# Regrouping of PSUM banks for the weight transposes and output products, halved first-layer transposes, and block-0 centring moved from GpSimd to VectorE and ScalarE

A Trainium2 kernel in raw Bass, reviewed for correctness before it was run.

## The reference

~~~python
import numpy as np
import jax
import jax.numpy as jnp
def _softmax(x, axis=-1):
    return jax.nn.softmax(x, axis=axis)
def _gelu(x):
    return jax.nn.gelu(x, approximate=True)
def _silu(x):
    return jax.nn.silu(x)
def _sigmoid(x):
    return jax.nn.sigmoid(x)
def _layernorm(x, axis=-1, eps=1e-05):
    m = jnp.mean(x, axis=axis, keepdims=True)
    v = jnp.var(x, axis=axis, keepdims=True)
    return (x - m) / jnp.sqrt(v + eps)
def _scatter_add(tgt, idx, src, axis=0):
    return tgt.at[idx].add(src)
def _segment_sum(src, seg, n):
    return jax.ops.segment_sum(src, seg, n)
kernel_name = 'mk_gnn_preln_d2_gnn_r32_da72ae'
def setup_inputs(seed: int=0):
    np.random.seed(seed)
    _w = jnp.asarray
    def _rec_inputs():
        import jax
        import jax.numpy as jnp
        _gk = jax.random.key(seed)
        x = -0.0002928 + 1 * jax.random.normal(jax.random.fold_in(_gk, 1), (256, 512), jnp.float32)
        src = jax.random.randint(jax.random.fold_in(_gk, 2), (8192,), 0, 256, jnp.int32)
        dst = jax.random.randint(jax.random.fold_in(_gk, 3), (8192,), 0, 256, jnp.int32)
        _o = jnp.argsort(dst, stable=True)
        src = src[_o]
        dst = dst[_o]
        return (x, src, dst)
    x, src, dst = _rec_inputs()
    def _L0_gnn_setup():
        import jax, jax.numpy as jnp
        import numpy as np
        N = 256
        D = 512
        E = 8192
        STEPS = 3
        key = jax.random.key(seed)
        k1, k2, k3 = jax.random.split(key, 3)
        x = jax.random.normal(k1, (N, D), dtype=jnp.float32)
        edge_index = jax.random.randint(k2, (2, E), 0, N, dtype=jnp.int32)
        W = jax.random.normal(k3, (D, D), dtype=jnp.float32) / np.sqrt(D)
        b = jnp.zeros((D,), dtype=jnp.float32)
        diffusion_weights = jnp.ones((STEPS + 1,), dtype=jnp.float32) / (STEPS + 1)
        return {'x': x, 'edge_index': edge_index, 'W': W, 'b': b, 'diffusion_weights': diffusion_weights}
    _L0_gnn_all = _L0_gnn_setup()
    _L0_gnn_in = {k: v for k, v in _L0_gnn_all.items() if k in ('W', 'b', 'diffusion_weights')}
    del _L0_gnn_all
    def _L1_gnn_setup():
        import jax, jax.numpy as jnp
        import numpy as np
        NUM_NODES = 256
        NUM_EDGES = 8192
        IN_C = 512
        OUT_C = 512
        key = jax.random.key(seed)
        k1, k2, k3, k4 = jax.random.split(key, 4)
        x = jax.random.normal(k1, (NUM_NODES, IN_C), dtype=jnp.float32)
        edge_index = jax.random.randint(k2, (2, NUM_EDGES), 0, NUM_NODES, dtype=jnp.int64)
        W = jax.random.normal(k3, (OUT_C, IN_C), dtype=jnp.float32) * (1.0 / np.sqrt(IN_C))
        b = jax.random.normal(k4, (OUT_C,), dtype=jnp.float32) * 0.01
        return {'x': x, 'edge_index': edge_index, 'W': W, 'b': b}
    _L1_gnn_all = _L1_gnn_setup()
    _L1_gnn_in = {k: v for k, v in _L1_gnn_all.items() if k in ('W', 'b')}
    del _L1_gnn_all
    return {'x': x, 'src': src, 'dst': dst, 'L0_gnn_W': _L0_gnn_in['W'], 'L0_gnn_b': _L0_gnn_in['b'], 'L0_gnn_diffusion_weights': _L0_gnn_in['diffusion_weights'], 'L1_gnn_W': _L1_gnn_in['W'], 'L1_gnn_b': _L1_gnn_in['b']}
def reference(x, src, dst, L0_gnn_W, L0_gnn_b, L0_gnn_diffusion_weights, L1_gnn_W, L1_gnn_b):
    import jax
    import jax.numpy as jnp
    def _L0_gnn_ref(x, edge_index, W, b, diffusion_weights):
        import jax, jax.numpy as jnp
        import numpy as np
        N = 256
        D = 512
        E = 8192
        STEPS = 3
        h = x @ W + b
        row, col = (edge_index[0], edge_index[1])
        adj = jnp.zeros((N, N), dtype=h.dtype)
        adj = adj.at[row, col].set(1.0)
        adj = adj.at[col, row].set(1.0)
        adj = adj + jnp.eye(N, dtype=h.dtype)
        row_sum = adj.sum(axis=1, keepdims=True)
        adj = adj / jnp.maximum(row_sum, 1.0)
        out = diffusion_weights[0] * h
        cur = h
        for i in range(STEPS):
            cur = adj @ cur
            out = out + diffusion_weights[i + 1] * cur
        return jax.nn.relu(out)
    def _L1_gnn_ref(x, edge_index, W, b):
        import jax, jax.numpy as jnp
        import numpy as np
        NUM_NODES = 256
        NUM_EDGES = 8192
        IN_C = 512
        OUT_C = 512
        n = x.shape[0]
        loop = jnp.arange(n, dtype=edge_index.dtype)
        rows = jnp.concatenate([edge_index[0], loop])
        cols = jnp.concatenate([edge_index[1], loop])
        adj = jnp.zeros((n, n), dtype=jnp.float32).at[rows, cols].set(1.0)
        deg = adj.sum(axis=1)
        deg_inv_sqrt = jnp.where(deg > 0, jax.lax.rsqrt(jnp.maximum(deg, 1e-30)), 0.0)
        norm = deg_inv_sqrt[:, None] * adj * deg_inv_sqrt[None, :]
        h = x @ W.T + b
        return norm @ h
    edge_index = jnp.stack([src, dst])
    h = jnp.maximum(_layernorm(x, axis=-1), 0.0)
    x = x + _L0_gnn_ref(h, edge_index, L0_gnn_W, L0_gnn_b, L0_gnn_diffusion_weights)
    h = jnp.maximum(_layernorm(x, axis=-1), 0.0)
    x = x + _L1_gnn_ref(h, edge_index, L1_gnn_W, L1_gnn_b)
    return x
_drawn_inputs = setup_inputs
def setup_inputs(seed=0):
    import zlib
    import numpy as np
    out = dict(_drawn_inputs(seed))
    spreads = {'L0_gnn_b': (0.0, 0.1), 'L0_gnn_diffusion_weights': (0.25, 0.6)}
    factors = {'L1_gnn_b': 6.683}
    for name, (base, spread) in spreads.items():
        noise = np.random.default_rng([zlib.crc32(name.encode()), seed]).standard_normal(out[name].shape)
        drawn = base * np.exp(spread * noise) if base else spread * noise
        out[name] = jnp.asarray(drawn.astype(out[name].dtype))
    for name, factor in factors.items():
        out[name] = (out[name] * factor).astype(out[name].dtype)
    return out
~~~

## The kernel before

This version passed the check below.

~~~python
from contextlib import ExitStack
import concourse.bass as bass
from concourse import mybir
F32 = mybir.dt.float32
BF16 = mybir.dt.bfloat16
FP16 = mybir.dt.float16
FP8 = mybir.dt.float8e5
I32 = mybir.dt.int32
U16 = mybir.dt.uint16
ALU = mybir.AluOpType
ACT = mybir.ActivationFunctionType
P = 128
EPS = 1e-5
def gnn_kernel(nc: bass.Bass, x, src, dst, w0, b0, dw, w1, b1, out):
    N, D = x.shape
    E = src.shape[0]
    NB = N // P
    DB = D // P
    CH = E // P
    BATCH = 8
    NBATCH = CH // BATCH
    GROUP_OF = [0, 0, 0, 1, 1, 1, 2, 2]
    NG = GROUP_OF[-1] + 1
    FOLD = 4096.0
    ONE8, FOLD8 = 60.0, 108.0
    ROUND = 1.5 * 2.0 ** 23 * FOLD
    assert NB == 2 and len(GROUP_OF) == NBATCH
    assert max(GROUP_OF.count(g) for g in range(NG)) * BATCH * P < FOLD
    assert GROUP_OF.count(NG - 1) * BATCH * P <= FOLD / 2
    HALF = D // 2
    WARMUP = 40
    SCALE = 256.0
    SA, SB = 8, 16
    TA, TB = 8, 8
    with ExitStack() as ctx:
        def sb(name, shape, dt):
            return ctx.enter_context(nc.sbuf_tensor(name, shape, dt))
        def sem(name):
            return ctx.enter_context(nc.semaphore(name))
        bank = [ctx.enter_context(nc.psum_tensor(f"bank{i}", [P, 512], F32)) for i in range(8)]
        count_ps = [bank[0], bank[1], bank[0]]
        h0T_ps = [bank[2], bank[3]]
        h_ps = [bank[4], bank[5]]
        sym_ps = [bank[6], bank[7]]
        m2_ps = [bank[6], bank[7]]
        m3_ps = [bank[0], bank[1]]
        small_ps = bank[7]
        z0_ps = bank[6]
        z1_ps = [bank[0], bank[1]]
        w1T_ps = [bank[2], bank[3]]
        g_ps = [bank[4], bank[5], bank[6], bank[7]]
        o_ps = [[bank[0], bank[1]], [bank[2], bank[3]]]
        idx = sb("idx", [P, 2, CH], I32)
        x_sb = sb("x_sb", [P, NB, D], F32)
        w0_sb = sb("w0_sb", [P, DB, D], F32)
        w1_sb = sb("w1_sb", [P, DB, D], F32)
        b0_row = sb("b0_row", [P, D], F32)
        b1_row = sb("b1_row", [P, D], F32)
        dw_sb = sb("dw_sb", [P, 4], F32)
        iota_lo = sb("iota_lo", [P, SB], U16)
        iota_hi = sb("iota_hi", [P, SA, 2], U16)
        ident = sb("ident", [P, P], F32)
        ident_bf = sb("ident_bf", [P, P], BF16)
        eye = sb("eye", [P, NB, N], BF16)
        ones = sb("ones", [P, 1], BF16)
        eps = sb("eps", [P, 1], F32)
        field = sb("field", [P, 4, CH, 2], U16)
        parity = sb("parity", [P, 2, CH, 2], U16)
        upper = sb("upper", [P, CH, 2], BF16)
        byte_s = sb("byte_s", [P, CH, 2], BF16)
        shift_d = sb("shift_d", [P, CH, 2], BF16)
        byte_d = sb("byte_d", [P, CH, 2], BF16)
        hi_s = sb("hi_s", [P, CH, SA, 2], BF16)
        lo_s = sb("lo_s", [P, CH, SB], BF16)
        lov_s = sb("lov_s", [P, CH, SB], BF16)
        hi_d = sb("hi_d", [P, CH, TA, 2], BF16)
        lo_d = sb("lo_d", [P, CH, TB], BF16)
        lov_d = sb("lov_d", [P, CH, TB], BF16)
        hot_s = sb("hot_s", [P, CH, N // 2], U16)
        hot_d = sb("hot_d", [P, CH, P // 2], U16)
        rounded = sb("rounded", [P, NG, N], F32)
        low = sb("low", [P, N], BF16)
        flags = sb("flags", [P, NG - 1, NB, N], BF16)
        prior = flags[:, NG - 2]
        own = sb("own", [P, NB, N], BF16)
        prior_eye = sb("prior_eye", [P, NB, N], BF16)
        total = sb("total", [P, NB, N], BF16)
        absent = sb("absent", [P, NB, N], BF16)
        loop = sb("loop", [P, NB, N], BF16)
        adj = sb("adj", [P, NB, N], BF16)
        rowsum = sb("rowsum", [P, NB], F32)
        deg256 = sb("deg256", [P, NB], F32)
        e256 = sb("e256", [P, NB], F32)
        e_hi = sb("e_hi", [P, NB], FP16)
        e_lo = sb("e_lo", [P, NB], F32)
        einv = sb("einv", [P, NB], F32)
        ea = sb("ea", [P, 2, NB, N], FP16)
        em = sb("em", [P, 2, NB, N], FP16)
        w0deg = sb("w0deg", [P, NB], F32)
        dws = sb("dws", [P, 2], F32)
        diag_w0 = sb("diag_w0", [P, NB, P], F32)
        adj_w1 = sb("adj_w1", [P, NB, N], F32)
        poly_b = sb("poly_b", [P, NB, N], F32)
        poly = sb("poly", [P, NB, N], F32)
        deg = sb("deg", [P, NB], F32)
        droot = sb("droot", [P, NB], F32)
        dinv = sb("dinv", [P, NB], F32)
        dpart = sb("dpart", [P, 3, NB], BF16)
        drest = sb("drest", [P, 2, NB], F32)
        rowsq = sb("rowsq", [P, NB], F32)
        dscale = sb("dscale", [P, NB], F32)
        dscaled = sb("dscaled", [P, NB], F32)
        dbias = sb("dbias", [P, NB], F32)
        igain = sb("igain", [P, NB], F32)
        dout = sb("dout", [P, NB], F32)
        beta = sb("beta", [P, NB], F32)
        scratch = sb("scratch", [P, 5, D], F32)
        negmean = sb("negmean", [P, 2, NB], F32)
        sumsq = sb("sumsq", [P, 2, NB], F32)
        std = sb("std", [P, NB], F32)
        rstd = sb("rstd", [P, NB], F32)
        usum = sb("usum", [P, 1], F32)
        stat1_sb = sb("stat1_sb", [P, 2, 6], F32)
        mv = sb("mv", [P, 2], F32)
        gain = sb("gain", [P, NB], F32)
        h0 = sb("h0", [P, NB, D], F32)
        h0T = sb("h0T", [P, NB, DB, P], F32)
        w1T = sb("w1T", [P, DB, D], F32)
        hw = sb("hw", [P, NB, D], F32)
        xd = sb("xd", [P, NB, D], F32)
        u = sb("u", [P, NB, D], F32)
        centred = sb("centred", [P, NB, D], F32)
        h1 = sb("h1", [P, 2, NB, D], FP16)
        gT = sb("gT", [P, DB, N], F32)
        x1 = sb("x1", [P, NB, D], F32)
        rest = sb("rest", [P, NB, D], F32)
        o_sb = sb("o_sb", [P, NB, D], F32)
        src_in, dst_in, dw_in, b0_in, b1_in = (sem(n) for n in ("src_in", "dst_in", "dw_in", "b0_in", "b1_in"))
        x_in = [sem(f"x_in{m}") for m in range(NB)]
        w0_in = [sem(f"w0_in{k}") for k in range(2)]
        w1_in = sem("w1_in")
        iota_ok, ident_ok, eye_ok, const_ok = (sem(n) for n in ("iota_ok", "ident_ok", "eye_ok", "const_ok"))
        zero_ok, identb_ok = sem("zero_ok"), sem("identb_ok")
        own_low, own_high = sem("own_low"), sem("own_high")
        fields_ok, bytes_ok, halves_ok, lov_ok = (sem(n) for n in ("fields_ok", "bytes_ok", "halves_ok", "lov_ok"))
        parity_ok, act_bytes = sem("parity_ok"), sem("act_bytes")
        hot_ok = sem("hot_ok")
        counted, rounded_ok, decoded, low_ok = (sem(n) for n in ("counted", "rounded_ok", "decoded", "low_ok"))
        negmean0, sumsq0, std0, rstd0, h0_ok = (sem(n) for n in ("negmean0", "sumsq0", "std0", "rstd0", "h0_ok"))
        h0T_done, h0T_ok, w1T_done, w1T_ok = (sem(n) for n in ("h0T_done", "h0T_ok", "w1T_done", "w1T_ok"))
        hw_done, hw_ok = sem("hw_done"), sem("hw_ok")
        sym_done, adj_ok, deg256_ok, e256_ok, ehi_ok, elo_ok = (
            sem(n) for n in ("sym_done", "adj_ok", "deg256_ok", "e256_ok", "ehi_ok", "elo_ok"))
        eahi_act = sem("eahi_act")
        prior_eye_ok, total_ok, absent_ok, loop_ok = (
            sem(n) for n in ("prior_eye_ok", "total_ok", "absent_ok", "loop_ok"))
        eahi_ok, ealo_ok, einv_ok, m2_done, emhi_ok, emlo_ok, m3_done = (
            sem(n) for n in ("eahi_ok", "ealo_ok", "einv_ok", "m2_done", "emhi_ok", "emlo_ok", "m3_done"))
        diag_ok, adjw_ok, polya_ok, polyb_ok, poly_ok, w0deg_ok, dws_ok, xd_ok = (
            sem(n) for n in ("diag_ok", "adjw_ok", "polya_ok", "polyb_ok", "poly_ok", "w0deg_ok", "dws_ok", "xd_ok"))
        deg_done, deg_ok, droot_ok, dinv_ok, dpart_ok, beta_done, beta_ok, dscale_ok, rowsq_ok, dbias_ok, dout_ok = (
            sem(n) for n in ("deg_done", "deg_ok", "droot_ok", "dinv_ok", "dpart_ok", "beta_done", "beta_ok",
                             "dscale_ok", "rowsq_ok", "dbias_ok", "dout_ok"))
        z_done, u_ok, negmean1, sumsq1, stat1, mv1, igain_ok, gain_ok = (
            sem(n) for n in ("z_done", "u_ok", "negmean1", "sumsq1", "stat1", "mv1", "igain_ok", "gain_ok"))
        centred0_ok, centred1_ok = sem("centred0_ok"), sem("centred1_ok")
        h1hi_ok, h1lo_ok, g_done, gT_act, gT_dve = (sem(n) for n in ("h1hi_ok", "h1lo_ok", "g_done", "gT_act", "gT_dve"))
        x1_ok, rest_ok, o_done, o_ok, stored = (sem(n) for n in ("x1_ok", "rest_ok", "o_done", "o_ok", "stored"))
        block = ctx.enter_context(nc.Block())
        @block.sync
        def _(sp):
            sp.dma_start(idx[:, 0, :], src.rearrange("(p c) -> p c", p=P)).then_inc(src_in, 16)
            for m in range(NB):
                sp.dma_start(x_sb[:, m, :], x[m * P:(m + 1) * P, :]).then_inc(x_in[m], 16)
            w0_v = w0.rearrange("(k p) n -> p k n", p=P)
            for k in range(2):
                sp.dma_start(w0_sb[:, 2 * k:2 * k + 2], w0_v[:, 2 * k:2 * k + 2]).then_inc(w0_in[k], 16)
            sp.dma_start(b0_row[:], b0.rearrange("(a d) -> a d", a=1).broadcast_to([P, D])).then_inc(b0_in, 16)
            sp.dma_start(w1_sb[:], w1.rearrange("(k p) n -> p k n", p=P)).then_inc(w1_in, 16)
            sp.dma_start(b1_row[:], b1.rearrange("(a d) -> a d", a=1).broadcast_to([P, D])).then_inc(b1_in, 16)
            for m in range(NB):
                for c in range(2):
                    sp.wait_ge(o_ok, 2 * m + c + 1)
                    sp.dma_start(out[m * P:(m + 1) * P, c * HALF:(c + 1) * HALF],
                                 o_sb[:, m, c * HALF:(c + 1) * HALF]).then_inc(stored, 16)
            sp.wait_ge(stored, 16 * 2 * NB)
        @block.gpsimd
        def _(pool):
            pool.memset(ident_bf[:], 0.0).then_inc(zero_ok, 1)
            pool.wait_ge(zero_ok, 1)
            pool.affine_select(ident_bf[:], ident_bf[:], pattern=[[1, P]], compare_op=ALU.not_equal, fill=1.0,
                               base=0, channel_multiplier=-1).then_inc(identb_ok, 1)
            pool.iota(iota_lo[:], [[1, SB]], base=0, channel_multiplier=0,
                      allow_small_or_imprecise_dtypes=True).then_inc(iota_ok, 1)
            pool.iota(iota_hi[:], [[1, SA], [0, 2]], base=0, channel_multiplier=0,
                      allow_small_or_imprecise_dtypes=True).then_inc(iota_ok, 1)
            pool.memset(ident[:], 0.0).then_inc(zero_ok, 1)
            pool.memset(eye[:], 0.0).then_inc(zero_ok, 1)
            pool.memset(ones[:], 1.0).then_inc(const_ok, 1)
            pool.memset(eps[:], EPS).then_inc(const_ok, 1)
            pool.wait_ge(zero_ok, 3)
            pool.affine_select(ident[:], ident[:], pattern=[[1, P]], compare_op=ALU.not_equal, fill=1.0,
                               base=0, channel_multiplier=-1).then_inc(ident_ok, 1)
            pool.affine_select(eye[:], eye[:], pattern=[[-P, NB], [1, N]], compare_op=ALU.not_equal, fill=1.0,
                               base=0, channel_multiplier=-1).then_inc(eye_ok, 1)
            pool.wait_ge(eye_ok, 1)
            pool.wait_ge(decoded, NG - 1)
            pool.tensor_tensor(prior_eye[:], prior, eye[:], ALU.add).then_inc(prior_eye_ok, 1)
            pool.wait_ge(prior_eye_ok, 1)
            pool.wait_ge(own_low, 1)
            pool.wait_ge(own_high, 1)
            pool.tensor_tensor(total[:], own[:], prior_eye[:], ALU.add).then_inc(total_ok, 1)
            for m in range(NB):
                pool.wait_ge(adjw_ok, m + 1)
                pool.wait_ge(diag_ok, m + 1)
                own_cols = adj_w1[:, m, m * P:(m + 1) * P]
                pool.tensor_tensor(own_cols, own_cols, diag_w0[:, m], ALU.add).then_inc(polya_ok, 1)
            pool.tensor_tensor(rowsq[:], rowsum[:], rowsum[:], ALU.mult).then_inc(rowsq_ok, 1)
            pool.wait_ge(deg_ok, 1)
            pool.tensor_scalar(dscale[:], deg[:], SCALE ** -2, None, ALU.mult).then_inc(dscale_ok, 1)
            pool.wait_ge(rowsq_ok, 1)
            pool.wait_ge(dscale_ok, 1)
            pool.tensor_scalar(dscaled[:], dscale[:], 1.0 / D, None, ALU.mult)
            pool.tensor_tensor(dbias[:], rowsq[:], dscale[:], ALU.mult).then_inc(dbias_ok, 1)
            pool.wait_ge(dbias_ok, 1)
            pool.tensor_scalar(dbias[:], dbias[:], EPS, None, ALU.mult).then_inc(dbias_ok, 1)
            pool.wait_ge(dinv_ok, 1)
            pool.tensor_copy(dpart[:, 0], dinv[:]).then_inc(dpart_ok, 1)
            pool.tensor_scalar(dout[:], dinv[:], 1.0 / SCALE, None, ALU.mult).then_inc(dout_ok, 1)
            pool.wait_ge(dpart_ok, 1)
            pool.tensor_tensor(drest[:, 0], dinv[:], dpart[:, 0], ALU.subtract).then_inc(dpart_ok, 1)
            pool.wait_ge(dpart_ok, 2)
            pool.tensor_copy(dpart[:, 1], drest[:, 0]).then_inc(dpart_ok, 1)
            pool.wait_ge(dpart_ok, 3)
            pool.tensor_tensor(dpart[:, 2], drest[:, 0], dpart[:, 1], ALU.subtract).then_inc(dpart_ok, 1)
            pool.wait_ge(u_ok, 1)
            pool.wait_ge(negmean1, 1)
            for c in range(2):
                half = slice(c * HALF, (c + 1) * HALF)
                pool.tensor_scalar(centred[:, 0, half], u[:, 0, half], negmean[:, 1, 0:1], 0.0, ALU.add,
                                   ALU.max).then_inc(centred0_ok, 1)
        @block.scalar
        def _(act):
            act.dma_start(idx[:, 1, :], dst.rearrange("(p c) -> p c", p=P)).then_inc(dst_in, 16)
            act.dma_start(dw_sb[:], dw.rearrange("(a d) -> a d", a=1).broadcast_to([P, 4])).then_inc(dw_in, 16)
            act.preload_act_table(ACT.Sqrt)
            act.wait_ge(parity_ok, 1)
            act.activation(shift_d[:], parity[:, 1], ACT.Copy, scale=255.0, bias=1.0).then_inc(act_bytes, 1)
            act.activation(byte_s[:], parity[:, 0], ACT.Copy, scale=255.0 * ONE8, bias=ONE8).then_inc(act_bytes, 1)
            def centre0(m):
                act.wait_ge(x_in[m], 16)
                act.activation(scratch[:, m], x_sb[:, m], ACT.Copy, scale=-1.0 / D,
                               accum_out=negmean[:, 0, m:m + 1]).then_inc(negmean0, 1)
                act.wait_ge(negmean0, m + 1)
                act.activation(h0[:, m], x_sb[:, m], ACT.Relu, bias=negmean[:, 0, m:m + 1]).then_inc(h0_ok, 1)
            def deviation0(m):
                act.activation(scratch[:, NB + m], x_sb[:, m], ACT.Square, bias=negmean[:, 0, m:m + 1],
                               accum_out=sumsq[:, 0, m:m + 1]).then_inc(sumsq0, 1)
            def take_h0(m):
                act.wait_ge(h0T_done, m + 1)
                act.activation(h0T[:, m].rearrange("p k n -> p (k n)"), h0T_ps[m][:, :], ACT.Copy).then_inc(h0T_ok, 1)
            centre0(0)
            take_h0(0)
            centre0(1)
            for m in range(NB):
                deviation0(m)
            act.wait_ge(sumsq0, NB)
            act.wait_ge(const_ok, 2)
            act.activation(std[:], sumsq[:, 0], ACT.Sqrt, scale=1.0 / D, bias=eps[:, 0:1]).then_inc(std0, 1)
            take_h0(1)
            def take_w1(k):
                act.wait_ge(w1T_done, k + 1)
                act.activation(w1T[:, k], w1T_ps[k % 2][:, :], ACT.Copy).then_inc(w1T_ok, 1)
            for g in range(NG - 1):
                act.wait_ge(counted, g + 1)
                act.activation(rounded[:, g], count_ps[g][:, 0:N], ACT.Copy, bias=ROUND).then_inc(rounded_ok, 1)
            act.wait_ge(rounded_ok, NG)
            act.activation(own[:, 1], rounded[:, NG - 1], ACT.Copy, bias=-ROUND).then_inc(own_high, 1)
            act.wait_ge(dw_in, 16)
            act.wait_ge(adj_ok, 1)
            act.activation(adj_w1[:, 0], adj[:, 0], ACT.Copy, scale=dw_sb[:, 1:2]).then_inc(adjw_ok, 1)
            act.wait_ge(adj_ok, NB)
            act.activation(w0deg[:], rowsum[:], ACT.Copy, scale=dw_sb[:, 0:1]).then_inc(w0deg_ok, 1)
            act.wait_ge(e256_ok, 1)
            act.activation(ea[:, 0, 1], adj[:, 1], ACT.Copy, scale=e256[:, 1:2]).then_inc(eahi_act, 1)
            act.activation(adj_w1[:, 1], adj[:, 1], ACT.Copy, scale=dw_sb[:, 1:2]).then_inc(adjw_ok, 1)
            def diagonal(m):
                act.activation(diag_w0[:, m], eye[:, m, m * P:(m + 1) * P], ACT.Copy,
                               scale=w0deg[:, m:m + 1]).then_inc(diag_ok, 1)
            act.wait_ge(eye_ok, 1)
            act.wait_ge(w0deg_ok, 1)
            diagonal(0)
            for m in range(NB):
                act.wait_ge(m2_done, m + 1)
                act.wait_ge(einv_ok, 1)
                act.activation(em[:, 0, m], m2_ps[m][:, 0:N], ACT.Copy, scale=einv[:, m:m + 1]).then_inc(emhi_ok, 1)
            diagonal(1)
            act.wait_ge(total_ok, 1)
            act.activation(absent[:], total[:], ACT.Relu, scale=-1.0, bias=1.0).then_inc(absent_ok, 1)
            act.wait_ge(absent_ok, 1)
            act.activation(loop[:], absent[:], ACT.Copy, scale=-1.0, bias=1.0).then_inc(loop_ok, 1)
            act.wait_ge(deg_ok, 1)
            act.activation(droot[:], deg[:], ACT.Sqrt).then_inc(droot_ok, 1)
            for m in range(NB):
                act.activation(xd[:, m], x_sb[:, m], ACT.Copy, scale=rowsum[:, m:m + 1]).then_inc(xd_ok, 1)
            take_w1(0)
            def value(m, c):
                half = slice(c * HALF, (c + 1) * HALF)
                act.wait_ge(gain_ok, m + 1)
                act.wait_ge((centred0_ok, centred1_ok)[m], c + 1)
                act.activation(h1[:, 0, m, half], centred[:, m, half], ACT.Copy,
                               scale=gain[:, m:m + 1]).then_inc(h1hi_ok, 1)
            act.wait_ge(u_ok, 1)
            act.activation(negmean[:, 1, 0:1], usum[:], ACT.Copy, scale=-1.0 / D).then_inc(negmean1, 1)
            act.wait_ge(negmean1, 1)
            act.activation(scratch[:, 2 * NB], u[:, 0], ACT.Square, bias=negmean[:, 1, 0:1],
                           accum_out=sumsq[:, 1, 0:1]).then_inc(sumsq1, 1)
            act.wait_ge(dbias_ok, 2)
            act.wait_ge(sumsq1, 1)
            act.activation(igain[:, 0:1], sumsq[:, 1, 0:1], ACT.Sqrt, scale=dscaled[:, 0:1],
                           bias=dbias[:, 0:1]).then_inc(igain_ok, 1)
            value(0, 0)
            value(0, 1)
            act.wait_ge(mv1, 1)
            act.activation(igain[:, 1:2], mv[:, 1:2], ACT.Sqrt, scale=dscale[:, 1:2],
                           bias=dbias[:, 1:2]).then_inc(igain_ok, 1)
            value(1, 0)
            value(1, 1)
            take_w1(1)
            take_w1(2)
            for c in (0, 2):
                act.wait_ge(g_done, c + 1)
                act.activation(gT[:, c], g_ps[c][:, 0:N], ACT.Copy).then_inc(gT_act, 1)
            take_w1(3)
            for m in range(NB):
                act.activation(x1[:, m], u[:, m], ACT.Copy, scale=einv[:, m:m + 1]).then_inc(x1_ok, 1)
        @block.vector
        def _(dve):
            halves = idx[:].bitcast(U16).rearrange("p s (c t) -> p s c t", t=2)
            def low_half(s):
                return halves[:, s, :, 0:1].broadcast_to([P, CH, 2])
            def field_of(f, s, shift_by, mask):
                return dve.tensor_scalar(field[:, f], low_half(s), shift_by, mask,
                                         ALU.logical_shift_right, ALU.bitwise_and)
            def paired(ap, n):
                return ap.rearrange("p c (a t) -> p c a t", a=1).broadcast_to([P, CH, n, 2])
            def shared(ap, n):
                return ap.rearrange("p (c n) t -> p c n t", c=1).broadcast_to([P, CH, n, 2])
            def in_pairs(ap):
                return ap.rearrange("p c (n t) -> p c n t", t=2)
            dve.wait_ge(src_in, 16)
            dve.tensor_scalar(parity[:, 0], low_half(0), 1, None, ALU.bitwise_and)
            field_of(0, 0, 5, SA - 1)
            field_of(1, 0, 1, SB - 1)
            dve.wait_ge(dst_in, 16)
            dve.tensor_scalar(parity[:, 1], low_half(1), 1, None, ALU.bitwise_and).then_inc(parity_ok, 1)
            field_of(2, 1, 4, TA - 1)
            field_of(3, 1, 1, TB - 1)
            dve.tensor_scalar(upper[:], low_half(1), float(P), FOLD8 - ONE8, ALU.is_ge, ALU.mult).then_inc(fields_ok, 1)
            dve.wait_ge(fields_ok, 1)
            dve.wait_ge(iota_ok, 2)
            lo_table = iota_lo[:].rearrange("p (n t) -> p n t", t=2)
            dve.tensor_tensor(in_pairs(lo_d[:]), shared(lo_table[:, 0:TB // 2], TB // 2),
                              paired(field[:, 3], TB // 2), ALU.is_equal)
            dve.tensor_tensor(in_pairs(lo_s[:]), shared(lo_table, SB // 2),
                              paired(field[:, 1], SB // 2), ALU.is_equal).then_inc(halves_ok, 1)
            dve.wait_ge(act_bytes, 1)
            dve.scalar_tensor_tensor(byte_d[:], upper[:], ONE8, shift_d[:], ALU.add, ALU.mult).then_inc(bytes_ok, 1)
            dve.tensor_tensor(hi_d[:], shared(iota_hi[:], TA), paired(field[:, 2], TA), ALU.is_equal)
            dve.tensor_tensor(hi_s[:], shared(iota_hi[:], SA), paired(field[:, 0], SA), ALU.is_equal)
            dve.wait_ge(halves_ok, 1)
            dve.wait_ge(bytes_ok, 1)
            dve.tensor_tensor(in_pairs(lov_d[:]), in_pairs(lo_d[:]), paired(byte_d[:], TB // 2), ALU.mult)
            dve.wait_ge(act_bytes, 2)
            dve.tensor_tensor(in_pairs(lov_s[:]), in_pairs(lo_s[:]), paired(byte_s[:], SB // 2),
                              ALU.mult).then_inc(lov_ok, 1)
            def expand(hot, hi, lov, na, nb, b):
                c = slice(b * BATCH, (b + 1) * BATCH)
                o = hot[:, c].rearrange("p c (a n t) -> p c a n t", a=na, t=2)
                i0 = hi[:, c].rearrange("p c a (n t) -> p c a n t", n=1).broadcast_to([P, BATCH, na, nb // 2, 2])
                i1 = lov[:, c].rearrange("p c (a n t) -> p c a n t", a=1, t=2).broadcast_to([P, BATCH, na, nb // 2, 2])
                return dve.tensor_tensor(o, i0, i1, ALU.mult)
            def batch(b):
                expand(hot_d, hi_d, lov_d, TA, TB, b)
                expand(hot_s, hi_s, lov_s, SA, SB, b).then_inc(hot_ok, 1)
            def decode(g):
                dve.wait_ge(rounded_ok, g + 1)
                v = count_ps[g][:, 0:N]
                if g == 0:
                    dve.tensor_scalar(flags[:, g, 1], v, FOLD, None, ALU.is_ge)
                    dve.scalar_tensor_tensor(flags[:, g, 0], rounded[:, g], ROUND, v, ALU.subtract,
                                             ALU.not_equal).then_inc(decoded, 1)
                    return
                dve.wait_ge(decoded, g)
                dve.scalar_tensor_tensor(low[:], rounded[:, g], ROUND, v, ALU.subtract,
                                         ALU.not_equal).then_inc(low_ok, 1)
                dve.scalar_tensor_tensor(flags[:, g, 1], v, FOLD, flags[:, g - 1, 1], ALU.is_ge, ALU.max)
                dve.wait_ge(low_ok, g)
                dve.tensor_tensor(flags[:, g, 0], low[:], flags[:, g - 1, 0], ALU.max).then_inc(decoded, 1)
            def take_hw(m):
                dve.wait_ge(b0_in, 16)
                dve.wait_ge(rstd0, 1)
                dve.wait_ge(hw_done, m + 1)
                dve.scalar_tensor_tensor(hw[:, m], h_ps[m][:, :], rstd[:, m:m + 1], b0_row[:], ALU.mult,
                                         ALU.add).then_inc(hw_ok, 1)
            dve.wait_ge(lov_ok, 1)
            for b in range(6):
                batch(b)
            decode(0)
            for b in range(6, NBATCH):
                batch(b)
            decode(1)
            v = count_ps[NG - 1][:, 0:N]
            dve.wait_ge(counted, NG)
            dve.tensor_scalar(rounded[:, NG - 1], v, ROUND, None, ALU.add).then_inc(rounded_ok, 1)
            dve.wait_ge(rounded_ok, NG)
            dve.scalar_tensor_tensor(own[:, 0], rounded[:, NG - 1], ROUND, v, ALU.subtract,
                                     ALU.not_equal).then_inc(own_low, 1)
            dve.wait_ge(std0, 1)
            dve.reciprocal(rstd[:], std[:]).then_inc(rstd0, 1)
            dve.wait_ge(eye_ok, 1)
            for m in range(NB):
                dve.wait_ge(sym_done, m + 1)
                dve.scalar_tensor_tensor(adj[:, m], sym_ps[m][:, 0:N], 1.0, eye[:, m], ALU.min, ALU.add,
                                         accum_out=rowsum[:, m:m + 1]).then_inc(adj_ok, 1)
            dve.wait_ge(adj_ok, NB)
            dve.tensor_scalar(deg256[:], rowsum[:], 1.0, 1.0 / SCALE, ALU.max, ALU.mult).then_inc(deg256_ok, 1)
            dve.wait_ge(deg256_ok, 1)
            dve.reciprocal(e256[:], deg256[:]).then_inc(e256_ok, 1)
            dve.wait_ge(e256_ok, 1)
            dve.tensor_copy(e_hi[:], e256[:]).then_inc(ehi_ok, 1)
            dve.tensor_scalar(ea[:, 0, 0], adj[:, 0], e256[:, 0:1], None, ALU.mult).then_inc(eahi_ok, 1)
            dve.wait_ge(ehi_ok, 1)
            dve.tensor_tensor(e_lo[:], e256[:], e_hi[:], ALU.subtract).then_inc(elo_ok, 1)
            dve.wait_ge(elo_ok, 1)
            for m in range(NB):
                dve.tensor_scalar(ea[:, 1, m], adj[:, m], e_lo[:, m:m + 1], None, ALU.mult).then_inc(ealo_ok, 1)
            dve.tensor_scalar(einv[:], e256[:], 1.0 / SCALE, None, ALU.mult).then_inc(einv_ok, 1)
            dve.wait_ge(dw_in, 16)
            dve.tensor_scalar(dws[:], dw_sb[:, 2:4], 1.0 / SCALE, None, ALU.mult).then_inc(dws_ok, 1)
            take_hw(0)
            for m in range(NB):
                dve.wait_ge(emhi_ok, m + 1)
                dve.wait_ge(einv_ok, 1)
                dve.scalar_tensor_tensor(em[:, 1, m], m2_ps[m][:, 0:N], einv[:, m:m + 1], em[:, 0, m], ALU.mult,
                                         ALU.subtract).then_inc(emlo_ok, 1)
            dve.wait_ge(dws_ok, 1)
            for m in range(NB):
                dve.wait_ge(polya_ok, m + 1)
                dve.scalar_tensor_tensor(poly_b[:, m], m2_ps[m][:, 0:N], dws[:, 0:1], adj_w1[:, m], ALU.mult,
                                         ALU.add).then_inc(polyb_ok, 1)
            for m in range(NB):
                dve.wait_ge(m3_done, m + 1)
                dve.wait_ge(polyb_ok, m + 1)
                dve.scalar_tensor_tensor(poly[:, m], m3_ps[m][:, 0:N], dws[:, 1:2], poly_b[:, m], ALU.mult,
                                         ALU.add).then_inc(poly_ok, 1)
            dve.wait_ge(deg_done, 1)
            dve.tensor_scalar(deg[:], small_ps[:, 0:NB], 1e-30, None, ALU.max).then_inc(deg_ok, 1)
            take_hw(1)
            dve.wait_ge(droot_ok, 1)
            dve.reciprocal(dinv[:], droot[:]).then_inc(dinv_ok, 1)
            def norm_gain1(m):
                dve.wait_ge(igain_ok, m + 1)
                dve.reciprocal(gain[:, m:m + 1], igain[:, m:m + 1]).then_inc(gain_ok, 1)
            def centre(c):
                cols = slice(c * HALF, (c + 1) * HALF)
                dve.wait_ge(mv1, 1)
                dve.tensor_scalar(centred[:, 1, cols], u[:, 1, cols], mv[:, 0:1], 0.0, ALU.subtract,
                                  ALU.max).then_inc(centred1_ok, 1)
            def remainder(m, c):
                cols = slice(c * HALF, (c + 1) * HALF)
                dve.wait_ge(gain_ok, m + 1)
                dve.wait_ge((centred0_ok, centred1_ok)[m], c + 1)
                dve.wait_ge(h1hi_ok, 2 * m + c + 1)
                dve.scalar_tensor_tensor(h1[:, 1, m, cols], centred[:, m, cols], gain[:, m:m + 1], h1[:, 0, m, cols],
                                         ALU.mult, ALU.subtract).then_inc(h1lo_ok, 1)
            dve.wait_ge(z_done, 1)
            dve.wait_ge(xd_ok, 1)
            dve.scalar_tensor_tensor(u[:, 0], z0_ps[:, :], 0.0, xd[:, 0], ALU.max, ALU.add,
                                     accum_out=usum[:]).then_inc(u_ok, 1)
            dve.wait_ge(xd_ok, 2)
            def join(c):
                cols = slice(c * HALF, (c + 1) * HALF)
                dve.wait_ge(z_done, c + 2)
                dve.scalar_tensor_tensor(u[:, 1, cols], z1_ps[c][:, 0:HALF], 0.0, xd[:, 1, cols], ALU.max,
                                         ALU.add).then_inc(u_ok, 1)
            def stats(c):
                cols = slice(c * HALF, (c + 1) * HALF)
                dve.wait_ge(u_ok, c + 2)
                dve.bn_stats(stat1_sb[:, c], u[:, 1, cols]).then_inc(stat1, 1)
            join(0)
            stats(0)
            join(1)
            norm_gain1(0)
            stats(1)
            dve.wait_ge(stat1, 2)
            dve.bn_aggr(mv[:], stat1_sb[:]).then_inc(mv1, 1)
            remainder(0, 0)
            centre(0)
            norm_gain1(1)
            centre(1)
            remainder(0, 1)
            dve.wait_ge(beta_done, 1)
            dve.tensor_tensor(beta[:], small_ps[:, 16:16 + NB], dinv[:], ALU.mult).then_inc(beta_ok, 1)
            remainder(1, 0)
            remainder(1, 1)
            for c in (1, 3):
                dve.wait_ge(g_done, c + 1)
                dve.tensor_copy(gT[:, c], g_ps[c][:, 0:N]).then_inc(gT_dve, 1)
            dve.wait_ge(b1_in, 16)
            dve.wait_ge(beta_ok, 1)
            dve.wait_ge(dout_ok, 1)
            for m in range(NB):
                dve.wait_ge(x1_ok, m + 1)
                dve.scalar_tensor_tensor(rest[:, m], b1_row[:], beta[:, m:m + 1], x1[:, m], ALU.mult,
                                         ALU.add).then_inc(rest_ok, 1)
            for m in range(NB):
                dve.wait_ge(rest_ok, m + 1)
                for c in range(2):
                    cols = slice(c * HALF, (c + 1) * HALF)
                    dve.wait_ge(o_done, 2 * m + c + 1)
                    dve.scalar_tensor_tensor(o_sb[:, m, cols], o_ps[m][c][:, 0:HALF], dout[:, m:m + 1], rest[:, m, cols],
                                             ALU.mult, ALU.add).then_inc(o_ok, 1)
        @block.tensor
        def _(pe):
            def cols(m):
                return slice(m * P, (m + 1) * P)
            hot_s8 = hot_s[:].bitcast(FP8)
            hot_d8 = hot_d[:].bitcast(FP8)
            pe.wait_ge(identb_ok, 1)
            for _ in range(WARMUP):
                pe.matmul(sym_ps[0][:, 0:P], ident_bf[:], ident_bf[:], start=True, stop=True)
            def turn_h0(m):
                pe.wait_ge(h0_ok, m + 1)
                for k in range(DB):
                    last = pe.transpose(h0T_ps[m][:, cols(k)], h0[:, m, cols(k)], ident[:])
                last.then_inc(h0T_done, 1)
            def turn_w1(k):
                pe.wait_ge(w1_in, 16)
                if k < 2:
                    pe.wait_ge(h0T_ok, k + 1)
                else:
                    pe.wait_ge(w1T_ok, k - 1)
                for o in range(DB):
                    last = pe.transpose(w1T_ps[k % 2][:, cols(o)], w1_sb[:, o, cols(k)], ident[:])
                last.then_inc(w1T_done, 1)
            def times_w0(m, k):
                if k == 0:
                    pe.wait_ge(h0T_ok, m + 1)
                pe.wait_ge(w0_in[k // 2], 16)
                mm = pe.matmul(h_ps[m][:, :], h0T[:, m, k], w0_sb[:, k], start=(k == 0), stop=(k == DB - 1))
                if k == DB - 1:
                    mm.then_inc(hw_done, 1)
            def count(b):
                g = GROUP_OF[b]
                first, final = b == GROUP_OF.index(g), b == NBATCH - 1 - GROUP_OF[::-1].index(g)
                pe.wait_ge(hot_ok, b + 1)
                if first and g >= 2:
                    pe.wait_ge(decoded, g - 1)
                for c in range(b * BATCH, (b + 1) * BATCH):
                    mm = pe.matmul(count_ps[g][:, 0:N], hot_d8[:, c, :], hot_s8[:, c, :],
                                   start=(first and c == b * BATCH), stop=(final and c == (b + 1) * BATCH - 1))
                if final:
                    mm.then_inc(counted, 1)
            pe.wait_ge(ident_ok, 1)
            turn_h0(0)
            times_w0(0, 0)
            times_w0(0, 1)
            count(0)
            turn_h0(1)
            count(1)
            count(2)
            for b in range(3, NBATCH):
                count(b)
            def add_both(m, of, first, final):
                pe.matmul(sym_ps[m][:, 0:N], ident_bf[:], of[:, m], start=first, stop=False)
                for k in range(NB):
                    last = pe.matmul(sym_ps[m][:, cols(k)], of[:, k, cols(m)], ident_bf[:],
                                     start=False, stop=(final and k == NB - 1))
                return last
            pe.wait_ge(decoded, NG - 1)
            for m in range(NB):
                add_both(m, prior, True, False)
            times_w0(0, 2)
            pe.wait_ge(own_low, 1)
            pe.wait_ge(own_high, 1)
            for m in range(NB):
                add_both(m, own[:], False, True).then_inc(sym_done, 1)
            times_w0(0, 3)
            times_w0(1, 0)
            pe.wait_ge(adj_ok, NB)
            for m in range(NB):
                for part, ready in ((0, eahi_ok), (1, ealo_ok)):
                    for k in range(NB):
                        if part == 0 and k == 1:
                            pe.wait_ge(eahi_act, 1)
                        else:
                            pe.wait_ge(ready, k + 1)
                        mm = pe.matmul(m2_ps[m][:, 0:N], adj[:, k, cols(m)], ea[:, part, k],
                                       start=(part == 0 and k == 0), stop=(part == 1 and k == NB - 1))
                mm.then_inc(m2_done, 1)
            times_w0(1, 1)
            for m in range(NB):
                for k in range(NB):
                    pe.wait_ge(emhi_ok, k + 1)
                    pe.matmul(m3_ps[m][:, 0:N], adj[:, k, cols(m)], em[:, 0, k], start=(k == 0), stop=False)
                    pe.wait_ge(emlo_ok, k + 1)
                    mm = pe.matmul(m3_ps[m][:, 0:N], adj[:, k, cols(m)], em[:, 1, k], start=False, stop=(k == NB - 1))
                mm.then_inc(m3_done, 1)
            times_w0(1, 2)
            times_w0(1, 3)
            pe.wait_ge(loop_ok, 1)
            pe.wait_ge(const_ok, 1)
            pe.wait_ge(polyb_ok, NB)
            for m in range(NB):
                for k in range(NB):
                    mm = pe.matmul(small_ps[:, m:m + 1], loop[:, k, cols(m)], ones[:], start=(k == 0), stop=(k == NB - 1))
            mm.then_inc(deg_done, 1)
            turn_w1(0)
            for k in range(NB):
                pe.wait_ge(poly_ok, k + 1)
                pe.wait_ge(hw_ok, k + 1)
                mm = pe.matmul(z0_ps[:, :], poly[:, k, cols(0)], hw[:, k], start=(k == 0), stop=(k == NB - 1))
            mm.then_inc(z_done, 1)
            for c in range(2):
                for k in range(NB):
                    mm = pe.matmul(z1_ps[c][:, 0:HALF], poly[:, k, cols(1)], hw[:, k, c * HALF:(c + 1) * HALF],
                                   start=(k == 0), stop=(k == NB - 1))
                mm.then_inc(z_done, 1)
            turn_w1(1)
            pe.wait_ge(dpart_ok, 4)
            for m in range(NB):
                for t in range(3):
                    for k in range(NB):
                        mm = pe.matmul(small_ps[:, 16 + m:17 + m], loop[:, k, cols(m)], dpart[:, t, k:k + 1],
                                       start=(t == 0 and k == 0), stop=(t == 2 and k == NB - 1))
            mm.then_inc(beta_done, 1)
            turn_w1(2)
            turn_w1(3)
            def gather(k):
                for c in range(DB):
                    for part, ready in ((0, h1hi_ok), (1, h1lo_ok)):
                        if c % 2 == 0:
                            pe.wait_ge(ready, 2 * k + c // 2 + 1)
                        mm = pe.matmul(g_ps[c][:, 0:N], h1[:, part, k, cols(c)], loop[:, k],
                                       start=(k == 0 and part == 0), stop=(k == NB - 1 and part == 1))
                    if k == NB - 1:
                        mm.then_inc(g_done, 1)
            pe.wait_ge(beta_ok, 1)
            gather(0)
            gather(1)
            def times_w1(m, k, c):
                mm = pe.matmul(o_ps[m][c][:, 0:HALF], gT[:, k, cols(m)], w1T[:, k, c * HALF:(c + 1) * HALF],
                               start=(k == 0), stop=(k == DB - 1))
                if k == DB - 1:
                    mm.then_inc(o_done, 1)
            for k in range(DB):
                pe.wait_ge((gT_act, gT_dve)[k % 2], k // 2 + 1)
                pe.wait_ge(w1T_ok, k + 1)
                for c in range(2):
                    times_w1(0, k, c)
            for c in range(2):
                for k in range(DB):
                    times_w1(1, k, c)
_INS = ["x", "src", "dst", "L0_gnn_W", "L0_gnn_b", "L0_gnn_diffusion_weights", "L1_gnn_W", "L1_gnn_b"]
def kernel(**inputs):
    import numpy as _np
    import concourse.bacc as _bacc
    from concourse import mybir as _mybir
    from concourse.bass_utils import run_bass_kernel_spmd as _run
    nc = _bacc.Bacc("TRN2", target_bir_lowering=False, num_devices=1)
    arrays, args = {}, []
    for name in _INS:
        a = _np.ascontiguousarray(inputs[name])
        arrays[f"in_{name}_dram"] = a
        args.append(nc.dram_tensor(f"in_{name}_dram", a.shape, _mybir.dt.from_np(a.dtype), kind="ExternalInput").ap())
    out = nc.dram_tensor("out_0_dram", arrays["in_x_dram"].shape, _mybir.dt.float32, kind="ExternalOutput").ap()
    gnn_kernel(nc, *args, out)
    r = _run(nc, [arrays], core_ids=[0])
    return r.results[0]["out_0_dram"]
~~~

## The change

The change shortens the critical path at both ends of the kernel. The first layer's normalised rows are produced, transposed and evacuated in two halves, so TensorE starts sooner. The fourth transpose of `w1` gets a bank of its own and is copied out by VectorE, while the output accumulators move to banks that are free by then. The centring of block 0 in the second layer leaves GpSimd and is split between VectorE and ScalarE.

~~~diff
--- before.py
+++ after.py
@@ -27,9 +27,9 @@
     assert NB == 2 and len(GROUP_OF) == NBATCH
     assert max(GROUP_OF.count(g) for g in range(NG)) * BATCH * P < FOLD
     assert GROUP_OF.count(NG - 1) * BATCH * P <= FOLD / 2
     HALF = D // 2
-    WARMUP = 40
+    WARMUP = 36
     SCALE = 256.0
     SA, SB = 8, 16
     TA, TB = 8, 8
     with ExitStack() as ctx:
@@ -46,11 +46,11 @@
         m3_ps = [bank[0], bank[1]]
         small_ps = bank[7]
         z0_ps = bank[6]
         z1_ps = [bank[0], bank[1]]
-        w1T_ps = [bank[2], bank[3]]
+        w1T_ps = [bank[2], bank[3], bank[2], bank[1]]
         g_ps = [bank[4], bank[5], bank[6], bank[7]]
-        o_ps = [[bank[0], bank[1]], [bank[2], bank[3]]]
+        o_ps = [[bank[0], bank[2]], [bank[4], bank[5]]]
         idx = sb("idx", [P, 2, CH], I32)
         x_sb = sb("x_sb", [P, NB, D], F32)
         w0_sb = sb("w0_sb", [P, DB, D], F32)
         w1_sb = sb("w1_sb", [P, DB, D], F32)
@@ -146,9 +146,10 @@
         parity_ok, act_bytes = sem("parity_ok"), sem("act_bytes")
         hot_ok = sem("hot_ok")
         counted, rounded_ok, decoded, low_ok = (sem(n) for n in ("counted", "rounded_ok", "decoded", "low_ok"))
         negmean0, sumsq0, std0, rstd0, h0_ok = (sem(n) for n in ("negmean0", "sumsq0", "std0", "rstd0", "h0_ok"))
-        h0T_done, h0T_ok, w1T_done, w1T_ok = (sem(n) for n in ("h0T_done", "h0T_ok", "w1T_done", "w1T_ok"))
+        h0T_done, h0T_ok, w1T_done, w1T_act, w1T_dve = (
+            sem(n) for n in ("h0T_done", "h0T_ok", "w1T_done", "w1T_act", "w1T_dve"))
         hw_done, hw_ok = sem("hw_done"), sem("hw_ok")
         sym_done, adj_ok, deg256_ok, e256_ok, ehi_ok, elo_ok = (
             sem(n) for n in ("sym_done", "adj_ok", "deg256_ok", "e256_ok", "ehi_ok", "elo_ok"))
         eahi_act = sem("eahi_act")
@@ -162,9 +163,9 @@
             sem(n) for n in ("deg_done", "deg_ok", "droot_ok", "dinv_ok", "dpart_ok", "beta_done", "beta_ok",
                              "dscale_ok", "rowsq_ok", "dbias_ok", "dout_ok"))
         z_done, u_ok, negmean1, sumsq1, stat1, mv1, igain_ok, gain_ok = (
             sem(n) for n in ("z_done", "u_ok", "negmean1", "sumsq1", "stat1", "mv1", "igain_ok", "gain_ok"))
-        centred0_ok, centred1_ok = sem("centred0_ok"), sem("centred1_ok")
+        centred_act, centred_dve = sem("centred_act"), sem("centred_dve")
         h1hi_ok, h1lo_ok, g_done, gT_act, gT_dve = (sem(n) for n in ("h1hi_ok", "h1lo_ok", "g_done", "gT_act", "gT_dve"))
         x1_ok, rest_ok, o_done, o_ok, stored = (sem(n) for n in ("x1_ok", "rest_ok", "o_done", "o_ok", "stored"))
         block = ctx.enter_context(nc.Block())
         @block.sync
@@ -232,14 +233,8 @@
             pool.wait_ge(dpart_ok, 2)
             pool.tensor_copy(dpart[:, 1], drest[:, 0]).then_inc(dpart_ok, 1)
             pool.wait_ge(dpart_ok, 3)
             pool.tensor_tensor(dpart[:, 2], drest[:, 0], dpart[:, 1], ALU.subtract).then_inc(dpart_ok, 1)
-            pool.wait_ge(u_ok, 1)
-            pool.wait_ge(negmean1, 1)
-            for c in range(2):
-                half = slice(c * HALF, (c + 1) * HALF)
-                pool.tensor_scalar(centred[:, 0, half], u[:, 0, half], negmean[:, 1, 0:1], 0.0, ALU.add,
-                                   ALU.max).then_inc(centred0_ok, 1)
         @block.scalar
         def _(act):
             act.dma_start(idx[:, 1, :], dst.rearrange("(p c) -> p c", p=P)).then_inc(dst_in, 16)
             act.dma_start(dw_sb[:], dw.rearrange("(a d) -> a d", a=1).broadcast_to([P, 4])).then_inc(dw_in, 16)
@@ -251,15 +246,20 @@
                 act.wait_ge(x_in[m], 16)
                 act.activation(scratch[:, m], x_sb[:, m], ACT.Copy, scale=-1.0 / D,
                                accum_out=negmean[:, 0, m:m + 1]).then_inc(negmean0, 1)
                 act.wait_ge(negmean0, m + 1)
-                act.activation(h0[:, m], x_sb[:, m], ACT.Relu, bias=negmean[:, 0, m:m + 1]).then_inc(h0_ok, 1)
+                for c in range(2):
+                    half = slice(c * HALF, (c + 1) * HALF)
+                    act.activation(h0[:, m, half], x_sb[:, m, half], ACT.Relu,
+                                   bias=negmean[:, 0, m:m + 1]).then_inc(h0_ok, 1)
             def deviation0(m):
                 act.activation(scratch[:, NB + m], x_sb[:, m], ACT.Square, bias=negmean[:, 0, m:m + 1],
                                accum_out=sumsq[:, 0, m:m + 1]).then_inc(sumsq0, 1)
             def take_h0(m):
-                act.wait_ge(h0T_done, m + 1)
-                act.activation(h0T[:, m].rearrange("p k n -> p (k n)"), h0T_ps[m][:, :], ACT.Copy).then_inc(h0T_ok, 1)
+                for c in range(2):
+                    act.wait_ge(h0T_done, 2 * m + c + 1)
+                    act.activation(h0T[:, m, 2 * c:2 * c + 2].rearrange("p k n -> p (k n)"), h0T_ps[c][:, 0:2 * P],
+                                   ACT.Copy).then_inc(h0T_ok, 1)
             centre0(0)
             take_h0(0)
             centre0(1)
             for m in range(NB):
@@ -269,9 +269,9 @@
             act.activation(std[:], sumsq[:, 0], ACT.Sqrt, scale=1.0 / D, bias=eps[:, 0:1]).then_inc(std0, 1)
             take_h0(1)
             def take_w1(k):
                 act.wait_ge(w1T_done, k + 1)
-                act.activation(w1T[:, k], w1T_ps[k % 2][:, :], ACT.Copy).then_inc(w1T_ok, 1)
+                act.activation(w1T[:, k], w1T_ps[k][:, :], ACT.Copy).then_inc(w1T_act, 1)
             for g in range(NG - 1):
                 act.wait_ge(counted, g + 1)
                 act.activation(rounded[:, g], count_ps[g][:, 0:N], ACT.Copy, bias=ROUND).then_inc(rounded_ok, 1)
             act.wait_ge(rounded_ok, NG)
@@ -306,9 +306,12 @@
             take_w1(0)
             def value(m, c):
                 half = slice(c * HALF, (c + 1) * HALF)
                 act.wait_ge(gain_ok, m + 1)
-                act.wait_ge((centred0_ok, centred1_ok)[m], c + 1)
+                if (m, c) == (0, 1):
+                    act.wait_ge(centred_act, 1)
+                else:
+                    act.wait_ge(centred_dve, m + c + 1)
                 act.activation(h1[:, 0, m, half], centred[:, m, half], ACT.Copy,
                                scale=gain[:, m:m + 1]).then_inc(h1hi_ok, 1)
             act.wait_ge(u_ok, 1)
             act.activation(negmean[:, 1, 0:1], usum[:], ACT.Copy, scale=-1.0 / D).then_inc(negmean1, 1)
@@ -318,8 +321,10 @@
             act.wait_ge(dbias_ok, 2)
             act.wait_ge(sumsq1, 1)
             act.activation(igain[:, 0:1], sumsq[:, 1, 0:1], ACT.Sqrt, scale=dscaled[:, 0:1],
                            bias=dbias[:, 0:1]).then_inc(igain_ok, 1)
+            act.activation(centred[:, 0, HALF:D], u[:, 0, HALF:D], ACT.Relu,
+                           bias=negmean[:, 1, 0:1]).then_inc(centred_act, 1)
             value(0, 0)
             value(0, 1)
             act.wait_ge(mv1, 1)
             act.activation(igain[:, 1:2], mv[:, 1:2], ACT.Sqrt, scale=dscale[:, 1:2],
@@ -330,9 +335,8 @@
             take_w1(2)
             for c in (0, 2):
                 act.wait_ge(g_done, c + 1)
                 act.activation(gT[:, c], g_ps[c][:, 0:N], ACT.Copy).then_inc(gT_act, 1)
-            take_w1(3)
             for m in range(NB):
                 act.activation(x1[:, m], u[:, m], ACT.Copy, scale=einv[:, m:m + 1]).then_inc(x1_ok, 1)
         @block.vector
         def _(dve):
@@ -465,13 +469,16 @@
             def centre(c):
                 cols = slice(c * HALF, (c + 1) * HALF)
                 dve.wait_ge(mv1, 1)
                 dve.tensor_scalar(centred[:, 1, cols], u[:, 1, cols], mv[:, 0:1], 0.0, ALU.subtract,
-                                  ALU.max).then_inc(centred1_ok, 1)
+                                  ALU.max).then_inc(centred_dve, 1)
             def remainder(m, c):
                 cols = slice(c * HALF, (c + 1) * HALF)
                 dve.wait_ge(gain_ok, m + 1)
-                dve.wait_ge((centred0_ok, centred1_ok)[m], c + 1)
+                if (m, c) == (0, 1):
+                    dve.wait_ge(centred_act, 1)
+                else:
+                    dve.wait_ge(centred_dve, m + c + 1)
                 dve.wait_ge(h1hi_ok, 2 * m + c + 1)
                 dve.scalar_tensor_tensor(h1[:, 1, m, cols], centred[:, m, cols], gain[:, m:m + 1], h1[:, 0, m, cols],
                                          ALU.mult, ALU.subtract).then_inc(h1lo_ok, 1)
             dve.wait_ge(z_done, 1)
@@ -488,8 +495,11 @@
                 cols = slice(c * HALF, (c + 1) * HALF)
                 dve.wait_ge(u_ok, c + 2)
                 dve.bn_stats(stat1_sb[:, c], u[:, 1, cols]).then_inc(stat1, 1)
             join(0)
+            dve.wait_ge(negmean1, 1)
+            dve.tensor_scalar(centred[:, 0, 0:HALF], u[:, 0, 0:HALF], negmean[:, 1, 0:1], 0.0, ALU.add,
+                              ALU.max).then_inc(centred_dve, 1)
             stats(0)
             join(1)
             norm_gain1(0)
             stats(1)
@@ -503,8 +513,10 @@
             dve.wait_ge(beta_done, 1)
             dve.tensor_tensor(beta[:], small_ps[:, 16:16 + NB], dinv[:], ALU.mult).then_inc(beta_ok, 1)
             remainder(1, 0)
             remainder(1, 1)
+            dve.wait_ge(w1T_done, 4)
+            dve.tensor_copy(w1T[:, 3], w1T_ps[3][:, :]).then_inc(w1T_dve, 1)
             for c in (1, 3):
                 dve.wait_ge(g_done, c + 1)
                 dve.tensor_copy(gT[:, c], g_ps[c][:, 0:N]).then_inc(gT_dve, 1)
             dve.wait_ge(b1_in, 16)
@@ -530,24 +542,29 @@
             pe.wait_ge(identb_ok, 1)
             for _ in range(WARMUP):
                 pe.matmul(sym_ps[0][:, 0:P], ident_bf[:], ident_bf[:], start=True, stop=True)
             def turn_h0(m):
-                pe.wait_ge(h0_ok, m + 1)
-                for k in range(DB):
-                    last = pe.transpose(h0T_ps[m][:, cols(k)], h0[:, m, cols(k)], ident[:])
-                last.then_inc(h0T_done, 1)
+                for c in range(2):
+                    pe.wait_ge(h0_ok, 2 * m + c + 1)
+                    if m > 0:
+                        pe.wait_ge(h0T_ok, 2 * (m - 1) + c + 1)
+                    for k in range(2):
+                        last = pe.transpose(h0T_ps[c][:, cols(k)], h0[:, m, cols(2 * c + k)], ident[:])
+                    last.then_inc(h0T_done, 1)
             def turn_w1(k):
                 pe.wait_ge(w1_in, 16)
                 if k < 2:
-                    pe.wait_ge(h0T_ok, k + 1)
+                    pe.wait_ge(h0T_ok, 2 + k + 1)
+                elif k == 2:
+                    pe.wait_ge(w1T_act, 1)
                 else:
-                    pe.wait_ge(w1T_ok, k - 1)
+                    pe.wait_ge(u_ok, 3)
                 for o in range(DB):
-                    last = pe.transpose(w1T_ps[k % 2][:, cols(o)], w1_sb[:, o, cols(k)], ident[:])
+                    last = pe.transpose(w1T_ps[k][:, cols(o)], w1_sb[:, o, cols(k)], ident[:])
                 last.then_inc(w1T_done, 1)
             def times_w0(m, k):
-                if k == 0:
-                    pe.wait_ge(h0T_ok, m + 1)
+                if k % 2 == 0:
+                    pe.wait_ge(h0T_ok, 2 * m + k // 2 + 1)
                 pe.wait_ge(w0_in[k // 2], 16)
                 mm = pe.matmul(h_ps[m][:, :], h0T[:, m, k], w0_sb[:, k], start=(k == 0), stop=(k == DB - 1))
                 if k == DB - 1:
                     mm.then_inc(hw_done, 1)
@@ -655,9 +672,12 @@
                 if k == DB - 1:
                     mm.then_inc(o_done, 1)
             for k in range(DB):
                 pe.wait_ge((gT_act, gT_dve)[k % 2], k // 2 + 1)
-                pe.wait_ge(w1T_ok, k + 1)
+                if k < 3:
+                    pe.wait_ge(w1T_act, k + 1)
+                else:
+                    pe.wait_ge(w1T_dve, 1)
                 for c in range(2):
                     times_w1(0, k, c)
             for c in range(2):
                 for k in range(DB):
~~~

## The check

The check is the build for the chip, then a run in the instruction-level simulator with its race detector on. The run must end, and the outputs must be finite and agree with the reference within bounds. The ways it can end:

A. it passes
B. a data race: two accesses to the same memory (SBUF, PSUM or DRAM) that nothing orders, a PSUM bank conflict among them
C. a semaphore race: a wait that different increments can meet, or an increment or clear that is not ordered with a wait and can change what the wait sees
D. deadlock or hang: instructions wait on each other for ever, whether the build finds the cycle, the simulator stops, or the run times out
E. NaN or inf turns up in an output or on the way
F. wrong values: finite, but they differ from the reference by more than the check allows
G. a read of memory that was never written or still holds another tile's data, or an access out of bounds
H. the build refuses the kernel: no space, an operand or instruction that the hardware rules do not allow, or a check of the builder such as low-precision accumulation
I. the chip stops the program with an error

## The review, before the run

**Halved h0 path.** `centre0` increments `h0_ok` twice per block, four in all. `turn_h0` waits for `2 * m + c + 1` and transposes columns `2 * c + k`, which lie inside half c.
- Banks 2 and 3 are reused for m=1 behind `pe.wait_ge(h0T_ok, 2 * (m - 1) + c + 1)`. That is 1 for bank 2 and 2 for bank 3, the matching ScalarE reads.
- `take_h0` reads only `0:2 * P`, which the two transposes fill.
- `times_w0` waits at k=0 and k=2 for `2 * m + k // 2 + 1`, giving 1, 2, 3, 4. Odd k uses the half already waited for.
- ScalarE runs `take_h0(0)` before `centre0(1)`, so TensorE's new wait in `turn_h0(1)` closes no cycle.

**w1 transposes.**
- k=0 and k=1 wait for `h0T_ok` 3 and 4, the last reads of banks 2 and 3.
- k=2 reuses bank 2 after `w1T_act` 1, which is `take_w1(0)`.
- k=3 takes bank 1, whose last reader is `join(1)` on `z1_ps[1]`. VectorE increments `u_ok` for `u[:, 0]`, `join(0)` and `join(1)`, so `pe.wait_ge(u_ok, 3)` covers it. Earlier users of bank 1 (`count_ps[1]`, `m3_ps[1]`) were read before `z1_ps[1]` was written.
- `w1T_done` reaches 4. ScalarE takes three and VectorE waits for 4 before copying bank 1, which TensorE never writes again.

**Output banks.**
- Bank 0 was last read by `join(0)`, before `u_ok` 3.
- Banks 4 and 5 held `g_ps[0]` and `g_ps[1]`. The m=0 loop waits for `gT_act` 1 and `gT_dve` 1 before any m=1 product.
- VectorE reads the outputs in `o_done` order: bank 0, 2, 4, 5. TensorE is in a different bank each time.

**Least trusted place.** `o_ps[0][1]` is bank 2, also `w1T_ps[2]`. At k=0 TensorE waits only for `w1T_act` 1, yet bank 2 is free only after `take_w1(2)`, increment 3. The wait that saves it is `gT_act` 1: ScalarE issues `take_w1(1)`, `take_w1(2)`, then the `gT[:, 0]` activation that increments it. By the Trainium skill's TensorE page, ScalarE's queue is strict FIFO, so that completion follows the bank 2 read.

The passing version relies on in-order completion in the same way. `parity[:, 0]` has no increment, yet ScalarE reads it after `parity_ok`. `dscaled` on GpSimd is covered only by `dbias_ok`. The pattern should therefore be accepted, though it is indirect.

**Centring.**
- VectorE writes the first half of block 0 after `dve.wait_ge(negmean1, 1)`. ScalarE produced `negmean` only after `u_ok` 1, so the same-engine read of `u[:, 0]` is ordered too.
- `centred_dve` counts block 0 first half = 1, `centre(0)` = 2, `centre(1)` = 3. The waits `m + c + 1` give 1, 2, 3 for (0,0), (1,0), (1,1).
- (0,1) uses `centred_act`, incremented by ScalarE's Relu. That Relu follows the `u_ok` and `negmean1` waits.
- Every new semaphore has a single incrementing engine, and no old semaphore name survives in a wait.

**Deadlock.** VectorE's wait for `negmean1` needs `take_w1(0)`, hence `turn_w1(0)`, which precedes z on TensorE. `norm_gain1(0)` needs `igain` 0, which needs only `u[:, 0]` and GpSimd's `dbias`. `remainder(0, 0)` needs `value(0, 0)`, which needs `gain_ok` 1 and `centred_dve` 1, both earlier. VectorE's wait for `w1T_done` 4 comes after `beta_ok`; TensorE reaches `turn_w1(3)` with `u_ok` 3 long done.

**Rest.** Relu with a `[P, 1]` bias is already used beside Sqrt. It computes the same add and max as before. Shapes of the new copies match, SBUF use is unchanged, and one semaphore is added to about a hundred. The output products' accumulation groups still start with `start=(k == 0)`, each in its own bank. `WARMUP` affects only timing.

Chances: A 93%, B 3%, C 0.5%, D 1%, E 0.3%, F 1%, G 0.4%, H 0.6%, I 0.2%.

Forecast: A

## The result

The version passed the check.

## Why

The run ended with finite outputs that agreed with the reference, and the race detector raised nothing. The changed orderings therefore held in the simulator. The code shows what carries each of them. The slips named below are worked out from the code and were not run.

**Bank 2, from `w1T_ps[2]` to `o_ps[0][1]`.** This is the most indirect reuse. TensorE's first product into bank 2 is in the trip k=0, behind `pe.wait_ge((gT_act, gT_dve)[k % 2], k // 2 + 1)` and `pe.wait_ge(w1T_act, k + 1)`. Those wait for `gT_act` 1 and `w1T_act` 1. ScalarE's read of bank 2 is `take_w1(2)`, the third increment of `w1T_act`, so that second wait does not cover it. The first wait does, because `take_w1(2)` stands before the loop `for c in (0, 2):` that increments `gT_act`. Moving `take_w1(2)` below that loop would leave the read unordered with the k=0 product.

**Bank 1, from `z1_ps[1]` to `w1T_ps[3]`.** `pe.wait_ge(u_ok, 3)` waits for `u[:, 0]`, `join(0)` and `join(1)`, and `join(1)` is the last reader of bank 1 before those transposes. A wait for 2 would let the transposes overwrite z before that read.

The output product had to leave bank 1 as well. VectorE's copy out of it is signalled by `w1T_dve`, which TensorE waits for only at k=3. With `o_ps[0][1]` still at `bank[1]`, the k=0 product would not be ordered with that copy.

**Banks 4 and 5 for the m=1 outputs.** The m=0 loop comes first and waits for `gT_act` 1 and `gT_dve` 1. Those are the copies out of `g_ps[0]` and `g_ps[1]`.

**Halved h0.** `h0_ok`, `h0T_done` and `h0T_ok` now reach 4. Bank `h0T_ps[c]` is written again for m=1 behind `pe.wait_ge(h0T_ok, 2 * (m - 1) + c + 1)`, so 1 and 2. `times_w0` waits for 1, 2, 3 and 4. The first two w1 transposes wait for `2 + k + 1`, so 3 and 4. Keeping the old `k + 1` there would have named only the m=0 halves, though `times_w0(1, 2)`, earlier on TensorE, already waits for 4, so the m=1 halves have been read by then in this order.

**Centring.** `centred_dve` counts the first half of block 0, then `centre(0)`, then `centre(1)`. The formula `m + c + 1` gives 1, 2 and 3 for (0,0), (1,0) and (1,1). For (0,1) it would also give 2, which is the increment of `centre(0)`, not that of the half that ScalarE writes. The branch on `(m, c) == (0, 1)` waits for that half's own increment, `centred_act`.

VectorE reads back its own `u[:, 0]` behind `dve.wait_ge(negmean1, 1)`. ScalarE gives that increment only after `u_ok` 1, so the write is complete by then.

**No cycle.** On VectorE, `beta_ok` is incremented before the wait for `w1T_done` 4. On TensorE, `turn_w1(3)` stands before `pe.wait_ge(beta_ok, 1)`. Neither engine holds what the other needs.

**Not settled.** The result gives no error margin, no timing and no sign of how close any pair of accesses came. It does not show whether the change made the kernel faster, nor what `WARMUP = 36` does to speed.

## On a chip

A run on a chip is not shown. The Trainium skill's page on PSUM says that two engines in one bank and quadrant at once raise an error and spoil data, so the reuse of bank 2 there rests on ScalarE finishing `take_w1(2)` before the `gT` copy that increments `gT_act`. That this order holds on silicon is read from the code's order on ScalarE and is not run.

## The review in hindsight

The forecast was right. The step that decided it was the bank 2 trace: the review saw that `w1T_act` 1 is too weak at k=0, looked for another wait that covers `take_w1(2)`, and found `gT_act` 1 behind it on ScalarE. It also counted `centred_dve` and `h0T_ok` through every trip and placed `beta_ok` before the wait for `w1T_done` 4.

One step is thinner than it reads. The review goes from "strict FIFO" to "so that completion follows the bank 2 read". Queue order is a statement about issue, and completion order is inferred from it. The precedents it gave, `parity[:, 0]` on VectorE and `dscaled` on GpSimd, are on other engines, so they support the simulator's rule rather than ScalarE itself.

## What to carry to other kernels

When a change moves PSUM banks between uses, list for each bank its last reader on each engine and the exact wait that stands before the next writer. If the obvious semaphore has too low a count, look for a later increment by the same reader engine, and check that the read stands before it in that engine's code and that the increment is attached to an engine instruction. Such cover rests on the engine completing in code order; a wait for the read's own increment does not. When one counter replaces two, write out its value for every trip, because a formula that fits most trips can name another tile's increment in one of them.
